# A change to a kernel

A Trainium2 kernel in raw Bass. Each change is traced through the code before it is run; then its result is given, and at the end why.

## The inputs

The reference program's inputs, by name, type and shape:

~~~text
x: float32 [16, 128, 256]
ctx_2048: float32 [16, 128, 256]
pos_BxS2: int32 [16, 128]
itok_BxS_4096_4607: int32 [16, 128]
L0_attn_wq: float32 [256, 256]
L0_attn_bq: float32 [256]
L0_attn_wk: float32 [256, 256]
L0_attn_bk: float32 [256]
L0_attn_wv: float32 [256, 256]
L0_attn_bv: float32 [256]
L0_attn_wo: float32 [256, 256]
L0_attn_bo: float32 [256]
L0_xattn_ssm_kernel: float32 [16, 256]
L0_xattn_D: float32 [16]
L0_ffn_gate_w: float32 [8, 256]
L0_ffn_w13: float32 [8, 512, 256]
L0_ffn_w2: float32 [8, 256, 256]
L0_ffn_sw1: float32 [256, 256]
L0_ffn_sw2: float32 [256, 256]
L0_ffn_sw3: float32 [256, 256]
L0_ffn_expert_bias: float32 [8]
L1_attn_Wq: float32 [256, 256]
L1_attn_Wk: float32 [256, 256]
L1_attn_Wv: float32 [256, 256]
L1_attn_Wo: float32 [256, 256]
L1_xattn_Wq: float32 [2048, 256]
L1_xattn_Wk: float32 [512, 256]
L1_xattn_Wv: float32 [512, 256]
L1_xattn_Wo: float32 [256, 2048]
L1_xattn_q_norm_w: float32 [128]
L1_xattn_k_norm_w: float32 [128]
L1_ffn_gate_w: float32 [16, 256]
L1_ffn_expert_gate_up: float32 [16, 352, 256]
L1_ffn_expert_down: float32 [16, 256, 176]
L1_ffn_shared_gate_up: float32 [1408, 256]
L1_ffn_shared_down: float32 [256, 704]
L1_ffn_shared_gate_vec: float32 [1, 256]
~~~

## The kernel

This version passes the check below. Parts that the changes do not touch are left out, as marked.

~~~python
from contextlib import ExitStack
import numpy as np
import concourse.bass as bass
from concourse import mybir
F32 = mybir.dt.float32
BF16 = mybir.dt.bfloat16
I32 = mybir.dt.int32
U32 = mybir.dt.uint32
ALU = mybir.AluOpType
ACT = mybir.ActivationFunctionType
AX = mybir.AxisListType
P = 128
NB = 16
D = 256
KC = D // P
NH = 16
LN_EPS = 1e-5
class Chain:
    def __init__(self, eng, sem, per, first=0):
        self.eng, self.sem, self.per, self.first = eng, sem, per, first
# ... lines 21 to 31 left out
        self.sem = ctx.enter_context(nc.semaphore(name + "_loaded"))
# ... lines 33 to 85 left out
    def sem(name):
        made.append(nc.alloc_semaphore(prefix + "_" + name))
        return made[-1]
# ... lines 89 to 97 left out
def layer_norm_stats(nc, link, r, stats, mv, ve, fence):
    link(nc.vector.bn_stats(stats[:, :], r))
    nc.vector.sem_inc(fence, 1)
    link(nc.vector.bn_aggr(mv[:, :], stats[:, :]))
    return nc.vector.tensor_scalar(ve[:, :], mv[:, 1:2], LN_EPS, None, ALU.add)
class ZeroRows:
    def __init__(self, nc, ctx, name, dram, rows, n):
        self.sem = ctx.enter_context(nc.semaphore(name + "_zeroed"))
# ... lines 106 to 110 left out
class Sorted:
# ... lines 112 to 125 left out
    def mark(self, nc, link, iota, idxf, between=None):
# ... lines 127 to 131 left out
        with nc.allow_low_precision(reason="the sums are 0 or 1"):
            link(nc.vector.tensor_reduce(self.mask[:, 4:4 + NB, :], self.oh.rearrange("p k b e -> p b e k"), AX.X, ALU.add))
# ... lines 134 to 144 left out
    def place(self, nc, link, ps_rank, ps_count, between=None):
# ... lines 146 to 149 left out
        for i, d in enumerate(self.steps):
# ... lines 151 to 158 left out
        link(nc.vector.tensor_reduce(self.slot.rearrange("p k b -> p (k b)"), self.slots.rearrange("p k b e -> p (k b) e"), AX.X, ALU.add))
        return nc.vector.tensor_copy(self.slot_u[:], self.slot[:])
    def experts(self, nc, link, number):
        E, T = self.E, self.T
        link(nc.vector.tensor_tensor(self.past[:], number[0:1, 0:T].unsqueeze(2).to_broadcast([1, T, E]),
                                     self.upto[0:1, :].unsqueeze(1).to_broadcast([1, T, E]), ALU.is_ge))
        link(nc.vector.tensor_reduce(self.expf[:], self.past[:], AX.X, ALU.add))
# ... lines 166 to 170 left out
def mx_scales(nc, link, v, amax, scale, inv):
    link(nc.vector.tensor_reduce(amax, v, AX.X, ALU.max, apply_absolute_value=True))
# ... lines 173 to 182 left out
def attention_stage(nc, g, name, w, biases, causal, to_conv, ahead, mxw=None):
    HD = D // NH
    X, ident = g["X"], g["ident"]
    with ExitStack() as ctx:
        sb = lambda n, s, dt=F32: ctx.enter_context(nc.sbuf_tensor(f"{name}_{n}", s, dt))
        sem = stage_semaphores(nc, ctx, name)
# ... lines 189 to 201 left out
        sums = [sb(f"sums{u}", [P, NH]) for u in range(2)]
# ... lines 203 to 209 left out
        stats, mv, ve, rstd = sb("stats", [P, 6]), sb("mv", [P, 2]), sb("ve", [P, 1]), sb("rstd", [P, 1])
# ... lines 211 to 223 left out
        ve_ready, rstd_ready, xn_ready, x_out = sem("ve_ready"), sem("rstd_ready"), sem("xn_ready"), sem("x_out")
        nT_done, nT_in, zeros_set = sem("nT_done"), sem("nT_in"), sem("zeros_set")
        dback, fence = sem("dve_back"), sem("fence")
        PG = NH // 4
        GROUPS = (0, 2, 1, 3)
# ... lines 229 to 238 left out
        with nc.Block() as block:
            @block.sync
            def _(sp):
                def row(b):
                    sp.wait_ge(xT_done, b)
                    sp.dma_start(xs[:], X[:, b, :]).then_inc(xs_in, 16)
# ... lines 245 to 266 left out
            def _(pe):
                pe.wait_ge(w.sem, w.total)
                pe.wait_ge(zeros_set, 1)
                def x_transposed(b):
                    pe.wait_ge(xs_in, 16 * b + 16)
                    pe.wait_ge(v_in, b)
                    for c in range(KC):
                        m = nc.tensor.transpose(ps_xv[:, 0, c * P:(c + 1) * P], xs[:, c * P:(c + 1) * P], ident[:])
                    m.then_inc(xT_done, 1)
                def project(b):
# ... lines 277 to 280 left out
                    for i, k in enumerate(("wq", "wk")):
# ... lines 282 to 304 left out
                def probs_transposed(b, i):
# ... lines 306 to 308 left out
                    for e in range(4):
                        m = nc.tensor.transpose(pT_bank[i % 2][:, e, :], prob[:, 4 * GROUPS[i] + e, :], ident[:])
# ... lines 311 to 325 left out
                def sums_transposed(b):
                    pe.wait_ge(spread_ready, b + 1)
                    for c in range(KC):
                        m = nc.tensor.transpose(ps_o[:, 1, c, :], spread[:, 8 * c:8 * c + 8, :].rearrange("p h d -> p (h d)"), ident[:])
# ... lines 330 to 338 left out
                def result_transposed(b, u):
# ... lines 340 to 342 left out
                    for c in range(KC):
                        m = nc.tensor.transpose(ps_o[:, 1, c, :], xn[u][:, c * P:(c + 1) * P], ident[:])
# ... lines 345 to 373 left out
            def _(act):
# ... lines 375 to 381 left out
                def queries(b):
                    act.wait_ge(qk_done, b + 1)
                    act.wait_ge(s_done, b)
                    for c in range(KC):
                        if biases:
                            m = nc.scalar.activation(qT[:, c, :], ps_qk[:, 0, c, :], ACT.Identity, bias=bqs[:, c:c + 1],
# ... lines 388 to 391 left out
                def exps(b, u, i):
# ... lines 393 to 395 left out
                    for e in range(4):
                        h, bank, at = 4 * GROUPS[i] + e, r + e // 2, 2 * c + e % 2
                        m = nc.scalar.activation(prob[:, h, :], ps_s[:, bank, at, :], ACT.Exp,
                                                 bias=nmax[:, bank, at:at + 1], accum_out=sums[u][:, h:h + 1])
# ... lines 400 to 438 left out
            def _(dve):
# ... lines 440 to 449 left out
                cb = Chain(dve, dback, 2)
# ... lines 451 to 475 left out
                def row_max(b):
                    dve.wait_ge(s_done, b + 1)
                    for i in range(2):
                        nc.vector.tensor_reduce(nmax[:, 2 * i:2 * i + 2], ps_s[:, 2 * i:2 * i + 2], AX.X, ALU.max,
                                                negate=True).then_inc(max_ready, 1)
                def reciprocals(b, u):
                    dve.wait_ge(p_ready, PG * b + PG)
                    dve.wait_ge(spread_ready, b)
                    nc.vector.reciprocal(rec[:], sums[u][:]).then_inc(rec_ready, 1)
# ... lines 485 to 489 left out
                def result(b, u):
                    cb.start(b)
                    dve.wait_ge(y_done, b + 1)
                    nc.vector.tensor_tensor(res[:], ps_y[:, 0, :], X[:, b, :], ALU.add).then_inc(y_read, 1)
                    dve.wait_ge(y_read, b + 1)
                    layer_norm_stats(nc, cb.link, res[:], stats, mv, ve, fence).then_inc(ve_ready, 1)
                    dve.wait_ge(rstd_ready, b + 1)
                    if to_conv:
                        dve.wait_ge(nT_done, count(b - 1))
                        nc.vector.tensor_scalar(xn[u][:], res[:], mv[:, 0:1], rstd[:, 0:1], ALU.subtract,
                                                ALU.mult).then_inc(xn_ready, 1)
                    nc.vector.tensor_scalar(X[:, b, :], res[:], mv[:, 0:1], rstd[:, 0:1], ALU.subtract,
                                            ALU.mult).then_inc(x_out, 1)
                    dve.wait_ge(x_out, b + 1)
                    cb.end()
# ... lines 505 to 537 left out
            def _(pool):
# ... lines 539 to 550 left out
                def period(k, u, has):
# ... lines 552 to 557 left out
                    if has(-1):
                        pool.wait_ge(ve_ready, k)
                        nc.gpsimd.tensor_tensor(rstd[:, 0:1], ve[:, 0:1], g["mhalf"][:, 0:1], ALU.pow).then_inc(rstd_ready, 1)
                periods(pool, period, *span)
def conv_stage(nc, g, w, th):
    H, I = 16, 8
    N = I * I * NB
    X, ident, QT, xT, gate = g["X"], g["ident"], g["QT"], g["xT"], w["gate"]
    with ExitStack() as ctx:
        sb = lambda n, s, dt=F32: ctx.enter_context(nc.sbuf_tensor(f"conv_{n}", s, dt))
        sem = stage_semaphores(nc, ctx, "conv")
# ... lines 569 to 574 left out
        res, mv, ve, rstd = ([sb(f"{n}{u}", shape) for u in range(2)] for n, shape in (
            ("res", [P, D]), ("mv", [P, 2]), ("ve", [P, 1]), ("rstd", [P, 1])))
        stats = sb("stats", [P, 6])
# ... lines 578 to 585 left out
        ve_ready, rstd_ready, x_out, chain = sem("ve_ready"), sem("rstd_ready"), sem("x_out"), sem("dve_steps")
        fence = sem("fence")
        rT_done, xT_in, l_done = sem("rT_done"), sem("xT_in"), sem("l_done")
        with nc.Block() as block:
            @block.gpsimd
            def _(pool):
# ... lines 592 to 602 left out
                def row(b, u):
                    pool.wait_ge(ve_ready, b + 1)
                    pool.wait_ge(x_out, count(b - 1))
                    nc.gpsimd.tensor_tensor(rstd[u][:, 0:1], ve[u][:, 0:1], g["mhalf"][:, 0:1], ALU.pow).then_inc(rstd_ready, 1)
                rounds2(pool, row, nothing)
            @block.tensor
            def _(pe):
# ... lines 610 to 624 left out
                def row(b, u):
                    pe.wait_ge(res_in, count(b - 1))
                    for c in range(KC):
                        m = nc.tensor.transpose(yT[u][:, c * P:(c + 1) * P], outT[:, c, b, :], ident[:])
                    m.then_inc(oT_done, 1)
                def route(b, u):
                    pe.wait_ge(x_out, b + 1)
                    pe.wait_ge(xT_in, count(b - 1))
                    for c in range(KC):
                        m = nc.tensor.transpose(rT[u][:, c, :], X[:, b, c * P:(c + 1) * P], ident[:])
# ... lines 635 to 661 left out
            def _(dve):
                dve.wait_ge(w.sem, w.total)
                cr = Chain(dve, chain, 2)
                def head_pair(k):
                    for u in range(2):
# ... lines 667 to 672 left out
                        for c in range(KC):
                            dve.wait_ge(y_read, 2 * h + c + 1)
                            nc.vector.tensor_reduce(outT[:, c, :, bass.ds(h * I, I)].rearrange("p b j -> p j b"), prod[c][:],
                                                    AX.X, ALU.add).then_inc(out_ready, 1)
                each(dve, head_pair, H // 2)
                def front(b, u):
                    cr.start(b)
                    dve.wait_ge(oT_done, b + 1)
                    nc.vector.tensor_tensor(res[u][:], yT[u], X[:, b, :], ALU.add).then_inc(res_in, 1)
                    dve.wait_ge(res_in, b + 1)
                    dve.wait_ge(rstd_ready, count(b - 1))
                    layer_norm_stats(nc, cr.link, res[u][:], stats, mv[u], ve[u], fence).then_inc(ve_ready, 1)
                    cr.end()
                def back(b, u):
                    dve.wait_ge(rstd_ready, b + 1)
                    nc.vector.tensor_scalar(X[:, b, :], res[u][:], mv[u][:, 0:1], rstd[u][:, 0:1], ALU.subtract,
# ... lines 689 to 697 left out
def mx_limits(nc, link, v, amax, least, most):
    link(nc.vector.tensor_reduce(amax, v, AX.X, ALU.max, apply_absolute_value=True))
# ... lines 700 to 711 left out
def sparse_mx_stage(nc, g, w, th, q, w13q, w2q, pos_dram, cos_t, sin_t, marks_dram, zeroed, xbuf, ybuf, ahead):
    E, K, F = MXE, MXK, D
    QROWS, NPAIR = 2, NB // 2
    FIRST, DEPTH, GAP = 8, 8, 5
    T, G = 4, MXTILES // 4
    NX = QROWS * K * D // MXBL
    X, ident, ident_b = g["X"], g["ident"], g["ident_b"]
    with ExitStack() as ctx:
        sb = lambda n, s, dt=F32: ctx.enter_context(nc.sbuf_tensor(f"mx_{n}", s, dt))
        bank = [ctx.enter_context(nc.psum_tensor(f"mx_bank{i}", [P, 512], F32)) for i in (0, 1, 4, 5, 6, 7)]
        bank16 = [ctx.enter_context(nc.psum_tensor(f"mx_half{i}", [P, 8, P], BF16)) for i in range(2)]
        sem = stage_semaphores(nc, ctx, "mx")
        sw13, sw2, ebias = w["sw13"], w["sw2"], w["ebias"]
        xT = g["xT"]
        acc = xT.rearrange("p b c s -> p b (c s)")
# ... lines 727 to 747 left out
        got = [a[:, K * i:K * (i + 1), :] for a in hv + hm for i in range(T // K)]
        stats, mv, ve, rstd = sb("stats", [P, 6]), sb("mv", [P, NB, 2]), sb("ve", [P, NB]), sb("rstd", [P, NB])
        ps_rank = bank[3][:, 0:NB * E].rearrange("p (b e) -> p b e", e=E)
        ps_count = bank[2][:, 0:E]
        ps_t = bank[0][:, 0:F].rearrange("p (c s) -> p c s", c=F // P)
        ps_sy = bank[1][:, 0:D]
        ps_h = [bank[i] for i in (4, 5, 0, 1)]
        ps_x, ps_q = bank16
        ps_y = [bank[2 + u].rearrange("p (t d) -> p t d", t=2) for u in range(2)]
# ... lines 757 to 761 left out
        up_done, ssilu, sh_ready, sT_done, sT_in, sy_done, acc_ready = (
            sem("up_done"), sem("ssilu"), sem("sh_ready"), sem("sT_done"), sem("sT_in"), sem("sy_done"), sem("acc_ready"))
# ... lines 764 to 769 left out
        got_in = [sem(f"got_in{i}") for i in range(DEPTH)]
        sums, ve_ready, rstd_ready, x_out, dback, fence = (
            sem("sums"), sem("ve_ready"), sem("rstd_ready"), sem("x_out"), sem("dve_back"), sem("fence"))
# ... lines 773 to 783 left out
        with nc.Block() as block:
            @block.sync
            def _(sp):
# ... lines 787 to 799 left out
                def values(b):
                    sp.dma_start(got[b % DEPTH][:], ybuf[MXSPARE + b * P * K:MXSPARE + (b + 1) * P * K, :].rearrange(
                        "(p k) d -> p k d", k=K)).then_inc(got_in[b % DEPTH], 16)
# ... lines 803 to 805 left out
                for b in range(NB):
                    if b >= DEPTH:
                        sp.wait_ge(sums, K * (b - DEPTH + 1))
                    values(b)
            @block.tensor
            def _(pe):
# ... lines 812 to 823 left out
                def shared_transposed(r):
                    pe.wait_ge(sh_ready, r + 1)
                    for c in range(F // P):
                        m = nc.tensor.transpose(ps_t[:, c, :], sh[r % 2][:, c * P:(c + 1) * P], ident[:])
                    m.then_inc(sT_done, 1)
                def shared_down(r):
                    pe.wait_ge(sT_in, r + 1)
                    pe.wait_ge(acc_ready, r)
# ... lines 832 to 892 left out
                shared_rows(0, FIRST)
                pe.wait_ge(wt_in, WG)
                pe.wait_ge(map_ready, 1)
                pe.wait_ge(sh_ready, FIRST)
                pe.wait_ge(acc_ready, FIRST)
                all_groups()
                pe.wait_ge(h_ready, MXTILES)
                shared_rows(FIRST, NB)
            @block.scalar
            def _(act):
# ... lines 903 to 906 left out
                def tables():
                    act.wait_ge(angles_ready, 1)
                    nc.scalar.activation(cosv, cosv, ACT.Sin, bias=quarter[:, 0:1], scale=-1.0)
# ... lines 910 to 918 left out
                def weighted(i):
                    act.wait_ge(topn_ready, 1)
                    act.wait_ge(xq_ready, count(i - 1))
                    for r in range(QROWS):
                        b = QROWS * i + r
                        for k in range(K):
                            m = nc.scalar.activation(xv[i % 2][:, r, k, :], X[:, b, :], ACT.Copy, scale=topn[:, k, b:b + 1])
# ... lines 926 to 948 left out
                for i in range(NPAIR + 1):
                    if i < NPAIR:
                        weighted(i)
                    if i < FIRST:
# ... lines 953 to 956 left out
                for r in range(FIRST, NB + 1):
                    if r < NB:
                        shared_silu(r)
                    if r > FIRST:
# ... lines 961 to 963 left out
            def _(dve):
# ... lines 965 to 999 left out
                ch.link(nc.vector.tensor_reduce(top.rearrange("p k b -> p (k b)"), order.slots.rearrange("p k b e -> p (k b) e"), AX.X, ALU.add))
# ... lines 1001 to 1026 left out
                def accumulate(r):
                    dve.wait_ge(sy_done, r + 1)
                    nc.vector.tensor_tensor(acc[:, r, :], ps_sy, X[:, r, :], ALU.add).then_inc(acc_ready, 1)
# ... lines 1030 to 1057 left out
                cb = Chain(dve, dback, 2 * NB)
                def combine(b):
                    dve.wait_ge(acc_ready, b + 1)
                    dve.wait_ge(got_in[b % DEPTH], 16 * (b // DEPTH + 1))
                    for k in range(K):
                        nc.vector.tensor_tensor(acc[:, b, :], acc[:, b, :], got[b % DEPTH][:, k, :], ALU.add).then_inc(sums, 1)
                        dve.wait_ge(sums, K * b + k + 1)
                    layer_norm_stats(nc, cb.link, acc[:, b, :], stats, mv[:, b, :], ve[:, b:b + 1], fence).then_inc(ve_ready, 1)
                def normalise(b):
                    dve.wait_ge(rstd_ready, b + 1)
                    nc.vector.tensor_scalar(X[:, b, :], acc[:, b, :], mv[:, b, 0:1], rstd[:, b:b + 1], ALU.subtract,
                                            ALU.mult).then_inc(x_out, 1)
                for i in range(NPAIR):
                    shared_hidden(i)
                    quantise(i)
                    if i:
                        accumulate(i - 1)
                accumulate(FIRST - 1)
                dve.wait_ge(xq_ready, NPAIR)
# ... lines 1077 to 1079 left out
                cb.start(0)
                done = 0
                for r in range(FIRST, NB):
                    shared_hidden(r)
                    if r - FIRST + GAP < 8:
                        angles(r - FIRST + GAP)
                    if r > FIRST:
                        accumulate(r - 1)
# ... lines 1088 to 1092 left out
                accumulate(NB - 1)
# ... lines 1094 to 1097 left out
                cb.end()
                dve.wait_ge(x_out, NB)
            @block.gpsimd
            def _(pool):
# ... lines 1102 to 1124 left out
                for b in range(NB):
                    pool.wait_ge(ve_ready, b + 1)
                    nc.gpsimd.tensor_tensor(rstd[:, b:b + 1], ve[:, b:b + 1], g["mhalf"][:, 0:1], ALU.pow).then_inc(rstd_ready, 1)
# ... lines 1128 to 1152 left out
def cross_stage(nc, g, w, ctx_rows, cos_t, sin_t, ahead):
    H, KH, HD, HF = 16, 4, RHD, RHD // 2
    REP, NG, NT, NP_ = H // KH, KH, 2, H // 2
    EPS, SCALE = 1e-6, float(np.float32(1.0) / np.sqrt(np.float32(HD)))
    X, ident = g["X"], g["ident"]
    with ExitStack() as ctx:
# ... lines 1159 to 1174 left out
        mx, nb, sums, rsum = sb("mx", [P, H]), sb("nb", [P, H]), sb("sums", [P, H]), sb("rsum", [P, H])
# ... lines 1176 to 1178 left out
        stats, mv, ve, rstd = sb("stats", [P, 6]), sb("mv", [P, 2]), sb("ve", [P, 1]), sb("rstd", [P, 1])
# ... lines 1180 to 1185 left out
        sem = stage_semaphores(nc, ctx, "x")
        S = {n: sem(n) for n in (
# ... lines 1188 to 1190 left out
            "ve_ready", "rstd_ready", "x_out", "fence", "max_ready", "dve_back", "pool_front", "ns_ready", "rsum_ready")}
        with nc.Block() as block:
            @block.sync
            def _(sp):
                def row(b):
                    sp.wait_ge(S["xT_done"], b)
                    sp.dma_start(xs[:], X[:, b, :]).then_inc(S["xs_in"], 16)
# ... lines 1198 to 1204 left out
            def _(pe):
                pe.wait_ge(w.sem, w.total)
                def project(bank, x, w):
                    for kc in range(KC):
                        m = nc.tensor.matmul(F[bank].rearrange("p r d -> p (r d)"), x[:, kc, :], w[:, kc, :],
                                             start=kc == 0, stop=kc == KC - 1)
                    return m
                def keys_transposed(b, i):
                    pe.wait_ge(S["k_ready"], NT * b + i + 1)
                    for h in range(KH):
                        m = nc.tensor.transpose(F[i][:, h, :], kr[i][:, h, :], ident[:])
# ... lines 1216 to 1218 left out
                def queries_transposed(b, j):
                    pe.wait_ge(S["q_ready"], NG * b + j + 1)
                    for h in range(REP):
                        m = nc.tensor.transpose(F[QBANK[j]][:, h, :], qr[:, j, h, :], ident[:])
                    m.then_inc(S["qT_done"], 1)
                def front(b, u, i):
                    if i == 0:
                        pe.wait_ge(S["xs_in"], 16 * b + 16)
                        pe.wait_ge(S["qT_in"], NG * b)
                        for c in range(KC):
                            m = nc.tensor.transpose(F[0][:, c, :], xs[:, c * P:(c + 1) * P], ident[:])
# ... lines 1230 to 1257 left out
                def probs_transposed(b, i):
# ... lines 1259 to 1262 left out
                    for e in range(2):
                        for kt in range(NT):
                            m = nc.tensor.transpose(ps_p[:, kt, e, :], prob[i % 2][:, e, kt * P:(kt + 1) * P], ident[:])
# ... lines 1266 to 1299 left out
            def _(act):
# ... lines 1301 to 1330 left out
                def exps(b, u, i):
                    act.wait_ge(S["nb_ready"], NP_ * b + i + 1)
                    act.wait_ge(S["pT_done"], count(NP_ * b + i - 1))
                    for e in range(2):
                        h = 2 * i + e
                        m = nc.scalar.activation(prob[i % 2][:, e, :], ps_s[i % 2][:, e, :], ACT.Exp, bias=nb[:, h:h + 1],
                                                 scale=rs[u][:, h:h + 1], accum_out=sums[:, h:h + 1])
# ... lines 1338 to 1368 left out
            def _(dve):
# ... lines 1370 to 1372 left out
                cb = Chain(dve, S["dve_back"], 2)
                def own_part(bank, which, own_, ss, sq):
                    nc.vector.tensor_reduce(ss, sq, AX.X, ALU.add)
                    nc.vector.tensor_tensor(own_[:], bank[:], tabs[:, which, 0, :].unsqueeze(1).to_broadcast([P, REP, HD]), ALU.mult)
                def other_part(bank, which, other_):
                    for lo, hi in ((0, HF), (HF, 0)):
                        m = nc.vector.tensor_tensor(other_[:, :, lo:lo + HF], bank[:, :, hi:hi + HF],
# ... lines 1380 to 1420 left out
                def row_max(b, u, i):
# ... lines 1422 to 1425 left out
                    nc.vector.tensor_reduce(mx[:, hs], ps_s[i % 2][:], AX.X, ALU.max).then_inc(S["max_ready"], 1)
                    dve.wait_ge(S["max_ready"], NP_ * b + i + 1)
                    nc.vector.scalar_tensor_tensor(nb[:, hs], mx[:, hs], -1.0, rs[u][:, hs], ALU.mult, ALU.mult).then_inc(S["nb_ready"], 1)
                def normalise(b, i):
                    dve.wait_ge(S["exp_ready"], NP_ * b + i + 1)
                    nc.vector.reciprocal(rsum[:, 2 * i:2 * i + 2], sums[:, 2 * i:2 * i + 2]).then_inc(S["rsum_ready"], 1)
# ... lines 1432 to 1436 left out
                def take_output(b):
                    dve.wait_ge(S["y_done"], b + 1)
                    nc.vector.tensor_tensor(res[:], ps_y, X[:, b, :], ALU.add).then_inc(S["y_read"], 1)
                def result(b):
                    cb.start(b)
                    dve.wait_ge(S["y_read"], b + 1)
                    layer_norm_stats(nc, cb.link, res[:], stats, mv, ve, S["fence"]).then_inc(S["ve_ready"], 1)
                    cb.end()
                    dve.wait_ge(S["rstd_ready"], b + 1)
                    nc.vector.tensor_scalar(X[:, b, :], res[:], mv[:, 0:1], rstd[:, 0:1], ALU.subtract,
# ... lines 1447 to 1472 left out
            def _(pool):
# ... lines 1474 to 1478 left out
                def front(b, u, i):
                    if i == 0:
                        pool.wait_ge(S["ns_ready"], 1)
                        pool.wait_ge(S["q_mean"], b)
                        for which, (norm, tok) in enumerate(((0, 1), (1, 0), (1, 1))):
                            for k, (weights, table) in enumerate(((nw, cos_t), (ns, sin_t))):
                                m = nc.gpsimd.tensor_tensor(tabs[:, which, k, :].rearrange("p (a f) -> p a f", a=2),
                                                            weights[:, norm, :].rearrange("p (a f) -> p a f", a=2),
                                                            table[:, b, tok, :].unsqueeze(1).to_broadcast([P, 2, HF]), ALU.mult)
                        m.then_inc(S["tabs_ready"], 1)
                    if i == 1:
                        cp.start(b)
                        for t_ in range(NT):
                            pool.wait_ge(S["k_mean"], NT * b + t_ + 1)
                            pool.wait_ge(S["kT_done"], count(NT * b + t_ - 1))
                            nc.gpsimd.tensor_tensor(rk[t_][:], ssk[t_][:], g["mhalf"][:, 0:1].to_broadcast([P, KH]), ALU.pow)
                            cp.link(nc.gpsimd.tensor_tensor(kr[t_][:], own[t_][:], other[t_][:], ALU.add))
                            nc.gpsimd.tensor_tensor(kr[t_][:], kr[t_][:], bcast(rk[t_][:, :], HD), ALU.mult).then_inc(S["k_ready"], 1)
                        cp.end()
                    if i in (3, 4, 5, 6):
                        add_queries(b, i - 3)
                    if i == 6:
                        pool.wait_ge(S["q_mean"], b + 1)
                        pool.wait_ge(S["rs_ready"], b)
                        nc.gpsimd.tensor_tensor(rq[:], ssq[:], g["mhalf"][:, 0:1].to_broadcast([P, H]), ALU.pow).then_inc(S["rq_ready"], 1)
                def deviation(b):
                    pool.wait_ge(S["ve_ready"], b + 1)
                    nc.gpsimd.tensor_tensor(rstd[:, 0:1], ve[:, 0:1], g["mhalf"][:, 0:1], ALU.pow).then_inc(S["rstd_ready"], 1)
                def slot(b, u, i, has):
                    if i == 0 and has(-1):
                        deviation(b - 1)
                    if has(1):
                        front(b + 1, 1 - u, i)
                for i in range(NP_):
                    front(0, 0, i)
                woven(pool, slot)
                deviation(NB - 1)
RE, RK = 16, 4
FI = 176
FH = FI // 2
SE = 704 // FI
TILES = (NB * P * RK + RE * (P - 1)) // P
XW = D + 2
SPARE = TILES * P
# ... lines 1523 to 1530 stand in the diff
        sb = lambda n, s, dt=F32: ctx.enter_context(nc.sbuf_tensor(f"m_{n}", s, dt))
        bank = [ctx.enter_context(nc.psum_tensor(f"m_bank{i}", [P, 512], F32)) for i in range(8)]
        sem = stage_semaphores(nc, ctx, "m")
        gw, wsg, wsd, weg, wed = w_sh["gate"], w_sh["gu"], w_sh["down"], w_ex["gu"], w_ex["down"]
        xT = g["xT"]
        acc = xT.rearrange("p b c s -> p b (c s)")
        lg, mx, th, sig = sb("lg", [P, NB, RE]), sb("mx", [P, NB]), sb("th", [P, NB]), sb("sig", [P, NB])
        pr, m8, idx, idxf = sb("pr", [P, NB, RE]), sb("m8", [P, NB, 8]), sb("idx", [P, NB, 8], U32), sb("idxf", [P, NB, 8])
        tops, tags = sb("tops", [P, NB]), sb("tags", [P, RK, NB, 2])
        order = Sorted(sb, RE, RK, TILES)
        expert, slot_u = order.expert, order.slot_u
        sls, hs, hTs = [sb(f"sls{u}", [P, FI]) for u in range(2)], [sb(f"hs{u}", [P, HID]) for u in range(2)], sb("hTs", [P, NCH, P])
        xs = [sb(f"xs{i}", [P, XW]) for i in range(NYB)]
        xTt, sl, h, hT = ([sb(f"{n}{u}", shape) for u in range(2)] for n, shape in (
            ("xTt", [P, KC, P]), ("sl", [P, FI]), ("h", [P, FI]), ("hT", [FH, 2, P])))
        ysb, place_u = [sb(f"ysb{i}", [P, D]) for i in range(NYB)], sb("place_u", [P, TILES], U32)
        marks = sb("marks", [P, RK * NB + TILES])
        place, spare = marks[:, 0:RK * NB].rearrange("p (k b) -> p k b", k=RK), marks[:, RK * NB:]
        room = Room(weg.rearrange("p c e f -> p (c e f)"))
        got = [room.take([P, 2 * RK, D]).rearrange("p (r k) d -> p r k d", r=2) for i in range(DEPTH)]
        stats, mv, ve, rstd = sb("stats", [P, 2, 6]), sb("mv", [P, NB, 2]), sb("ve", [P, NB]), sb("rstd", [P, NB])
        ps_q = [bank[u].rearrange("p (r c s) -> p r c s", r=QROWS, c=KC) for u in range(2)]
        ps_l = bank[2][:, 0:NB * (RE + 1)].rearrange("p (b e) -> p b e", e=RE + 1)
        ps_rank = bank[3][:, 0:NB * RE].rearrange("p (b e) -> p b e", e=RE)
        ps_count = bank[7][:, 0:RE]
        ps_t = [bank[u].rearrange("p (i s) -> p i s", s=P) for u in range(2)]
# ... lines 1557 to 1562 stand in the diff
        up_done, ssilu, hs_ready, sT_done, sT_in, sy_done, acc_ready = (
            sem("up_done"), sem("ssilu"), sem("hs_ready"), sem("sT_done"), sem("sT_in"), sem("sy_done"), sem("acc_ready"))
        scattered = [sem(f"scattered{half}") for half in range(2)]
        marks_in, marked, place_ready = sem("marks_in"), sem("marked"), sem("place_ready")
        xs_in, y_stored = [sem(f"xs_in{i}") for i in range(NYB)], [sem(f"y_stored{i}") for i in range(NYB)]
# ... lines 1568 to 1577 stand in the diff
            hi = (TILES - 4) // 4
            for k in range(-lead, 4):
                peeled(k)
            with eng.Fori(1, hi) as j:
                for v in range(4):
                    period(j, v, lambda i: True)
            for k in range(4 * hi, TILES + lag):
                peeled(k)
        with nc.Block() as block:
            @block.sync
            def _(sp):
                sp.dma_start(marks[:], marks_dram).then_inc(marks_in, 16)
                w_ex.fetch(sp)
                for half in range(2):
                    sp.wait_ge(scattered[half], 16 * RK * NB // 2)
                def load(j, v, has):
                    k = 4 * j + v
                    if not isinstance(k, int) or k >= NYB:
                        sp.wait_ge(h_ready, k - NYB + 1)
                    sp.dma_start(xs[v][:], xbuf[bass.ds(k * P, P), :]).then_inc(xs_in[v], 16)
                def values(i):
                    sp.dma_start(got[i % DEPTH][:], ybuf[SPARE + 2 * i * P * RK:SPARE + 2 * (i + 1) * P * RK, :].rearrange(
                        "(r p k) d -> p r k d", r=2, k=RK)).then_inc(got_in[i % DEPTH], 16)
                def store(b):
                    sp.wait_ge(x_out, b + 1)
                    sp.dma_start(out[b], X[:, b, :]).then_inc(stored, 16)
                tile_periods(sp, load, 0, 0)
                for i in range(NYB):
                    sp.wait_ge(y_stored[i], 16 * ((TILES + NYB - 1 - i) // NYB))
                for i in range(NPAIR):
                    if i >= DEPTH:
                        sp.wait_ge(sums, RK * (i - DEPTH + 1))
                    values(i)
                for b in range(NB):
                    store(b)
                sp.wait_ge(stored, 16 * NB)
            @block.tensor
            def _(pe):
                pe.wait_ge(w_sh.sem, w_sh.total)
                def rows_transposed(i):
                    pe.wait_ge(qT_in, count(i - 1))
                    for r in range(QROWS):
                        for c in range(KC):
                            m = nc.tensor.transpose(ps_q[i % 2][:, r, c, :], X[:, QROWS * i + r, c * P:(c + 1) * P], ident[:])
# ... lines 1622 to 1631 left out
                def shared_up(r, e):
                    pe.wait_ge(hs_ready, count(SE * r + e - 1))
# ... lines 1634 to 1636 left out
                def shared_transposed(r, u):
                    pe.wait_ge(hs_ready, SE * r + (3 if u == 0 else SE))
                    pe.wait_ge(sT_in, count(2 * (r - 1) + u + 1))
                    for i in range(4 * u, min(4 * u + 4, NCH)):
                        n = LASTK if i == NCH - 1 else P
                        m = nc.tensor.transpose(ps_t[u][0:n, i % 4, :], hs[r % 2][:, i * P:i * P + n], ident[:])
                    m.then_inc(sT_done, 1)
                def shared_down(r, u):
                    pe.wait_ge(sT_in, 2 * r + u + 1)
                    if u == 0:
                        pe.wait_ge(acc_ready, r)
# ... lines 1648 to 1652 left out
                def shared_rows(lo, hi, after):
                    for r in range(lo, hi + 1):
                        for e in range(SE):
# ... lines 1656 to 1663 left out
                def tokens_transposed(k):
# ... lines 1665 to 1667 left out
                    for c in range(KC):
                        m = nc.tensor.transpose(ps_x[u][:, c, :], xs[k % NYB][:, c * P:(c + 1) * P], ident[:])
                    m.then_inc(xT_done, 1)
                def hidden_transposed(k):
# ... lines 1672 to 1674 left out
                    for i in range(2):
                        m = nc.tensor.transpose(ps_t[u][0:FH, i, :], h[u][:, i * FH:(i + 1) * FH], ident[:])
# ... lines 1677 to 1683 left out
                                             start=kc == 0, stop=kc == KC - 1)
                    m.then_inc(h_done, 1)
                def tile_down(k, e):
                    u = k % 2
                    pe.wait_ge(hT_in, k + 1)
                    pe.wait_ge(y_read, count(k - 1))
                    for i in range(2):
                        m = nc.tensor.matmul(ps_y[u], hT[u][:, i, :], wed[:, bass.ds(e, 1), i, :].rearrange("p a d -> p (a d)"),
                                             start=i == 0, stop=i == 1)
                    m.then_inc(y_done, 1)
                def all_tiles():
                    e = dict(enumerate(expert_numbers(nc, "moe", expert, 0, 4, RE - 1)))
                    tokens_transposed(0)
                    for k in range(TILES + 1):
                        if k + 1 < TILES:
                            tokens_transposed(k + 1)
                        if k:
                            hidden_transposed(k - 1)
                        if k < TILES:
                            tile_up(k, e[k])
                        if k % 4 == 2 and k + 2 < TILES:
                            n = min(4, TILES - k - 2)
                            e.update(zip(range(k + 2, k + 2 + n), expert_numbers(nc, "moe", expert, k + 2, n, RE - 1)))
                        if k:
                            tile_down(k - 1, e.pop(k - 1))
                rows_transposed(0)
                rows_transposed(1)
                for i in range(NPAIR):
                    logits(i)
                    if i + 2 < NPAIR:
                        rows_transposed(i + 2)
                def route_between(r, e):
                    if r == 1 and e == 0:
                        ranks()
                shared_rows(0, FIRST, route_between)
                pe.wait_ge(map_ready, 1)
                pe.wait_ge(w_ex.sem, w_ex.total)
                pe.wait_ge(acc_ready, FIRST)
# ... lines 1722 to 1727 stand in the diff
                    act.wait_ge(qT_done, i + 1)
                    nc.scalar.copy(xT[:, QROWS * i:QROWS * i + QROWS], ps_q[i % 2][:]).then_inc(qT_in, 1)
                act.wait_ge(lg_ready, 1)
                nc.scalar.activation(pr[:], lg[:], ACT.Exp)
                nc.scalar.activation(th[:].unsqueeze(2), ps_l[:, :, RE:RE + 1], ACT.Tanh, scale=0.5).then_inc(exp_ready, 1)
                def shared_silu(r, e):
                    n = SE * r + e
                    act.wait_ge(up_done, n + 1)
                    act.wait_ge(hs_ready, count(n - 1))
                    nc.scalar.activation(sls[e % 2][:], ps_h[e % 2][:, 0:FI], ACT.Silu).then_inc(ssilu, 1)
                def shared_in(r, u):
                    act.wait_ge(sT_done, 2 * r + u + 1)
                    act.wait_ge(sy_done, r)
                    if u == 0:
                        m = nc.scalar.copy(hTs[:, 0:4, :], ps_t[0][:])
                    else:
                        nc.scalar.copy(hTs[:, 4, :], ps_t[1][:, 0, :])
                        m = nc.scalar.copy(hTs[0:LASTK, 5, :], ps_t[1][0:LASTK, 1, :])
                    m.then_inc(sT_in, 1)
                def normalise(i):
                    for b in (2 * i, 2 * i + 1):
                        act.wait_ge(rstd_ready, b + 1)
                        nc.scalar.activation(minus[:, b:b + 1], mv[:, b, 0:1], ACT.Copy, scale=-1.0).then_inc(shifted, 1)
# ... lines 1751 to 1757 stand in the diff
                        for e in range(SE):
                            if r < hi:
                                shared_silu(r, e)
                            if r > lo and e < 2:
                                shared_in(r - 1, e)
                            if back and e == 2 and r > lo + 1:
                                normalise(r - lo - 2)
                def tile_period(j, v, has):
                    k, u = 4 * j + v, v % 2
                    if has(1):
                        act.wait_ge(xT_done, k + 2)
                        if has(-1):
                            act.wait_ge(h_done, k)
                        nc.scalar.copy(xTt[1 - u][:], ps_x[1 - u][:]).then_inc(xT_in, 1)
                    if has(-1):
                        act.wait_ge(hT_done, k)
                        if has(-3):
                            act.wait_ge(y_done, k - 2)
                        nc.scalar.copy(hT[1 - u][:], ps_t[1 - u][0:FH, 0:2, :]).then_inc(hT_in, 1)
                    if has(0):
                        act.wait_ge(h_done, k + 1)
                        if has(-2):
                            act.wait_ge(h_ready, k - 1)
                        nc.scalar.activation(sl[u][:], ps_h[u][:, 0:FI], ACT.Silu).then_inc(silu_ready, 1)
                shared_rows(0, FIRST)
                tile_periods(act, tile_period, 1, 1)
                shared_rows(FIRST, NB, back=True)
                for i in range(NB - FIRST - 1, NPAIR):
                    normalise(i)
            @block.vector
            def _(dve):
                def shared_hidden(r, e):
                    n = SE * r + e
                    if e == 0:
                        dve.wait_ge(sT_done, count(2 * (r - 1)))
                    dve.wait_ge(ssilu, n + 1)
                    nc.vector.tensor_tensor(hs[r % 2][:, e * FI:(e + 1) * FI], ps_h[e % 2][:, FI:2 * FI], sls[e % 2][:],
# ... lines 1795 to 1798 left out
                dve.wait_ge(l_done, NPAIR)
                ch.link(nc.vector.tensor_reduce(mx[:], ps_l[:, :, 0:RE], AX.X, ALU.max))
                nc.vector.tensor_tensor(lg[:], ps_l[:, :, 0:RE], bcast(mx[:, :], RE), ALU.subtract).then_inc(lg_ready, 1)
                dve.wait_ge(exp_ready, 1)
                ch.link(nc.vector.tensor_reduce(tops[:], pr[:], AX.X, ALU.add))
# ... lines 1804 to 1818 left out
                ch.link(nc.vector.tensor_reduce(tops[:], m8[:, :, 0:RK], AX.X, ALU.add))
                ch.link(nc.vector.reciprocal(tops[:], tops[:]))
                ch.link(nc.vector.tensor_tensor(tags[:, :, :, 1:2].rearrange("p k b o -> p b (k o)"), m8[:, :, 0:RK], bcast(tops[:, :], RK), ALU.mult))
                shared_hidden(1, 0)
                dve.wait_ge(rank_done, 1)
                order.place(nc, ch.link, ps_rank, ps_count, between=lambda i: shared_hidden(1, 1)).then_inc(slots_ready, 1)
                shared_hidden(1, 2)
                shared_hidden(1, 3)
                def accumulate(r):
                    dve.wait_ge(sy_done, r + 1)
                    nc.vector.scalar_tensor_tensor(acc[:, r, :], ps_y[0], sig[:, r:r + 1], X[:, r, :], ALU.mult,
                                                   ALU.add).then_inc(acc_ready, 1)
                def tile_period(j, v, has):
                    k, u = 4 * j + v, v % 2
                    if has(0):
                        dve.wait_ge(silu_ready, k + 1)
                        if has(-2):
                            dve.wait_ge(hT_done, k - 1)
                        nc.vector.scalar_tensor_tensor(h[u][:], ps_h[u][:, FI:2 * FI], xs[v][:, D + 1:XW], sl[u][:], ALU.mult,
                                                       ALU.mult).then_inc(h_ready, 1)
                    if has(1):
                        dve.wait_ge(xs_in[(v + 1) % NYB], 16 * (j + (v + 1) // NYB + 1))
                        nc.vector.tensor_tensor(place_u[:, bass.ds(k + 1, 1)], xs[(v + 1) % NYB][:, D:D + 1], spare[:, bass.ds(k + 1, 1)],
                                                ALU.max).then_inc(place_ready, 1)
                    if has(-1):
                        dve.wait_ge(y_done, k)
                        if has(-5):
                            dve.wait_ge(y_stored[(v - 1) % NYB], 16 * (j + (v - 1) // NYB))
                        nc.vector.tensor_copy(ysb[(v - 1) % NYB][:], ps_y[1 - u]).then_inc(y_read, 1)
                cb = Chain(dve, dback, 2 * NB)
                cb.start(0)
                def add(i, k):
                    both = acc[:, 2 * i:2 * i + 2, :]
                    if k == 0:
                        dve.wait_ge(acc_ready, 2 * i + 2)
                        dve.wait_ge(got_in[i % DEPTH], 16 * (i // DEPTH + 1))
                    else:
                        dve.wait_ge(sums, RK * i + k)
                    nc.vector.tensor_tensor(both, both, got[i % DEPTH][:, :, k, :], ALU.add).then_inc(sums, 1)
# ... lines 1858 to 1865 stand in the diff
                        shared_hidden(r, e)
                    accumulate(r - 1)
                    if r == 2:
                        order.experts(nc, ch.link, g["number"]).then_inc(map_ready, 1)
                        ch.end()
                accumulate(FIRST - 1)
                tile_periods(dve, tile_period, 1, 1)
                for r in range(FIRST, NB):
                    for e in range(SE):
                        shared_hidden(r, e)
                        if e == 0 and r > FIRST + 1:
                            accumulate(r - 2)
                        n = SE * (r - FIRST) + e - LAG
                        if n >= 0:
                            add(n // RK, n % RK)
# ... lines 1881 to 1892 stand in the diff
                pool.wait_ge(slots_ready, 1)
                pool.wait_ge(zeroed.sem, zeroed.total)
                for k in range(RK):
                    for half in range(2):
                        rows = slice(half * NB // 2, (half + 1) * NB // 2)
                        if k:
                            pool.wait_ge(scattered[half], 16 * k * NB // 2)
                        nc.gpsimd.tensor_copy(XA[:, rows, D:XW], tags[:, k, rows, :]).then_inc(marked, 1)
                        pool.wait_ge(marked, 2 * k + half + 1)
                        for b in range(NB)[rows]:
                            nc.gpsimd.indirect_dma_start(xbuf, bass.IndirectOffsetOnAxis(ap=slot_u[:, k, b:b + 1], axis=0),
                                                         XA[:, b, :], None).then_inc(scattered[half], 16)
                def deviation(b):
                    pool.wait_ge(ve_ready, b + 1)
                    nc.gpsimd.tensor_tensor(rstd[:, b:b + 1], ve[:, b:b + 1], g["mhalf"][:, 0:1], ALU.pow).then_inc(rstd_ready, 1)
                for k in range(TILES):
                    pool.wait_ge(place_ready, k + 1)
                    pool.wait_ge(y_read, k + 1)
                    nc.gpsimd.indirect_dma_start(ybuf, bass.IndirectOffsetOnAxis(ap=place_u[:, k:k + 1], axis=0),
                                                 ysb[k % NYB][:], None).then_inc(y_stored[k % NYB], 16)
                for b in range(NB):
                    deviation(b)
def build(nc, t, out):
    with ExitStack() as ctx:
        g = {}
        sb = lambda n, s, dt=F32: ctx.enter_context(nc.sbuf_tensor(n, s, dt))
        for n, s in (("XA", [P, NB, XW]), ("ident", [P, P]), ("half", [P, 2]), ("causal", [P, P]), ("mhalf", [P, 1]), ("iota", [P, NH]),
                     ("tri", [P, P]), ("number", [P, TILES]), ("zero", [P, 4 * MXW])):
            g[n] = sb(n, s)
        g["X"] = g["XA"][:, :, 0:D]
        for n in ("ident_b", "tri_b", "ones_b"):
            g[n] = sb(n, [P, P], BF16)
        g["freq_dram"] = t["c_freq"]
        started, stored = ctx.enter_context(nc.semaphore("started")), ctx.enter_context(nc.semaphore("stored"))
        mxq = sb("mxq", [P, WG, WROWS * D], BF16)
        g["xT"], th = sb("xT", [P, NB, KC, P]), sb("th", [P, NB, MXE])
        scratch = {n: nc.dram_tensor(n, (rows * P, width), dt, kind="Internal").ap() for n, rows, width, dt in (
            ("mx_in", MXTILES, MXW, BF16), ("mx_out", MXTILES + MXK * NB, D, F32), ("moe_in", TILES + 1, XW, F32), ("moe_out", TILES + RK * NB, D, F32))}
        zero_mx = ZeroRows(nc, ctx, "mx", scratch["mx_in"], g["zero"][:].bitcast(BF16), MXTILES // 8)
        zero_moe = ZeroRows(nc, ctx, "moe", scratch["moe_in"], g["zero"][:, 0:4 * XW], (TILES + 1) // 4)
        with ExitStack() as part:
# ... lines 1934 to 1946 left out
            g["QT"] = part.enter_context(nc.sbuf_tensor("QT", [P, KC, NB, P], F32))
            with nc.Block() as block:
                @block.sync
                def _(sp):
                    sp.dma_start(taps[:], t["kern"]).then_inc(taps_in, 16)
                    sp.dma_start(d_tap[:], t["D"]).then_inc(taps_in, 16)
                    sp.dma_start(g["X"][:], t["x"].rearrange("b s d -> s b d")).then_inc(started, 16)
                    for n in ("ident", "half", "causal", "mhalf", "iota", "tri", "number"):
# ... lines 1955 to 1962 left out
                def _(dve):
# ... lines 1964 to 1969 left out
                    nc.vector.tensor_copy(g["ident_b"][:], g["ident"][:]).then_inc(stored, 1)
# ... lines 1971 to 1985 left out
        with ExitStack() as outer:
            room = Room(mxq.rearrange("p g k -> p (g k)").bitcast(F32))
            w_sh = Loads(nc, outer, "w_sh", {
                "gate": ([P, KC, RE + 1], t["L1_ffn_gate"]),
                "gu": ([P, KC, SE, 2 * FI], t["L1_ffn_shared_gu"]), "down": ([P, -(-SE * FI // P), D], t["L1_ffn_shared_down"])},
# ... lines 1991 to 2005 left out
def kernel(**inputs):
# ... lines 2007 to 2034 left out
    h["L1_ffn_shared_gu"] = a["L1_ffn_shared_gate_up"].reshape(2, SE, FI, KC, P).transpose(4, 3, 1, 0, 2).reshape(P, KC, SE, 2 * FI)
# ... lines 2036 to 2047 left out
    h["c_marks"] = np.concatenate([SPARE + RK * token + k for k in range(RK)] + [np.arange(TILES)[None, :] * P + p[:, None]],
# ... lines 2049 to 2062 left out
~~~

## The check

Each version is built for the chip and then run in the instruction-level simulator with its race detector on. The run must end, and the outputs must be finite and agree with the reference within bounds. A version can fail by a data race, a semaphore race, a deadlock, NaN or inf, wrong values, a read of memory that it has not written, or a refusal by the build. The simulator fills memory that was never written with NaN and refuses most reads of bytes that still belong to an earlier tile.

## Change 1, to the kernel above

~~~diff
--- before.py
+++ after.py
@@ -1523,8 +1523,9 @@
 def sparse_moe_stage(nc, g, w_sh, w_ex, marks_dram, zeroed, xbuf, ybuf, out):
     HID = SE * FI
     NCH, LASTK = -(-HID // P), HID % P
-    FIRST = 13
+    FIRST = 12
     QROWS, NPAIR = 2, NB // 2
+    SPLIT = NPAIR // 2
     DEPTH, NYB, LAG = 5, 4, 3
     X, XA, ident = g["X"], g["XA"], g["ident"]
     with ExitStack() as ctx:
@@ -1557,6 +1558,7 @@
         ps_x = [bank[2 + u][:, 0:D].rearrange("p (c s) -> p c s", c=KC) for u in range(2)]
         ps_h = [bank[4 + u][:, 0:2 * FI] for u in range(2)]
         ps_y = [bank[6 + u][:, 0:D] for u in range(2)]
+        ps_sum = {2 * SPLIT + n: bank[b][:, 0:D] for n, b in enumerate((2, 3, 7, 4, 5, 0, 1, 6))}
         qT_done, qT_in, l_done, lg_ready, exp_ready = sem("qT_done"), sem("qT_in"), sem("l_done"), sem("lg_ready"), sem("exp_ready")
         mask_ready, rank_done, slots_ready, map_ready, steps = (
             sem("mask_ready"), sem("rank_done"), sem("slots_ready"), sem("map_ready"), sem("dve_route"))
@@ -1568,10 +1570,12 @@
         xT_done, xT_in, h_done, silu_ready, h_ready = sem("xT_done"), sem("xT_in"), sem("h_done"), sem("silu_ready"), sem("h_ready")
         hT_done, hT_in, y_done, y_read = sem("hT_done"), sem("hT_in"), sem("y_done"), sem("y_read")
         got_in = [sem(f"got_in{i}") for i in range(DEPTH)]
-        sums = sem("sums")
+        sums, bank_sums = sem("sums"), sem("bank_sums")
         shift, minus, shifted = sb("shift", [P, NB]), sb("minus", [P, NB]), sem("shifted")
         ve_ready, rstd_ready, x_out, dback, fence, stored = (
             sem("ve_ready"), sem("rstd_ready"), sem("x_out"), sem("dve_back"), sem("fence"), sem("stored"))
+        def summed(b):
+            return acc[:, b, :] if b < 2 * SPLIT else ps_sum[b]
         def tile_periods(eng, period, lead, lag):
             def peeled(k):
                 period(k // 4, k % 4, lambda i: 0 <= k + i < TILES)
@@ -1722,6 +1726,15 @@
                 all_tiles()
                 pe.wait_ge(y_read, TILES)
                 shared_rows(FIRST, NB, lambda r, e: None)
+                for b in range(2 * SPLIT, NB):
+                    i = b // 2
+                    pe.wait_ge(got_in[i % DEPTH], 16 * (i // DEPTH + 1))
+                    if b == NB - 1:
+                        pe.wait_ge(acc_ready, NB)
+                    for k in range(RK):
+                        nc.tensor.matmul(ps_sum[b], ident[:], got[i % DEPTH][:, b % 2, k, :], start=k == 0, stop=False)
+                    pe.wait_ge(acc_ready, b + 1)
+                    nc.tensor.matmul(ps_sum[b], ident[:], acc[:, b, :], start=False, stop=True).then_inc(bank_sums, 1)
             @block.scalar
             def _(act):
                 for i in range(NPAIR):
@@ -1751,7 +1764,7 @@
                         act.wait_ge(shifted, 2 * b + 1)
                         nc.scalar.activation(shift[:, b:b + 1], minus[:, b:b + 1], ACT.Copy, scale=rstd[:, b:b + 1]).then_inc(shifted, 1)
                         act.wait_ge(shifted, 2 * b + 2)
-                        nc.scalar.activation(X[:, b, :], acc[:, b, :], ACT.Identity, bias=shift[:, b:b + 1],
+                        nc.scalar.activation(X[:, b, :], summed(b), ACT.Identity, bias=shift[:, b:b + 1],
                                              scale=rstd[:, b:b + 1]).then_inc(x_out, 1)
                 def shared_rows(lo, hi, back=False):
                     for r in range(lo, hi + 1):
@@ -1858,8 +1871,11 @@
                 def statistics(i):
                     for u in range(2):
                         b = 2 * i + u
-                        dve.wait_ge(sums, RK * (i + 1))
-                        layer_norm_stats(nc, cb.link, acc[:, b, :], stats[:, u, :], mv[:, b, :], ve[:, b:b + 1], fence).then_inc(ve_ready, 1)
+                        if i < SPLIT:
+                            dve.wait_ge(sums, RK * (i + 1))
+                        else:
+                            dve.wait_ge(bank_sums, b - 2 * SPLIT + 1)
+                        layer_norm_stats(nc, cb.link, summed(b), stats[:, u, :], mv[:, b, :], ve[:, b:b + 1], fence).then_inc(ve_ready, 1)
                 accumulate(0)
                 for r in range(2, FIRST):
                     for e in range(SE):
@@ -1881,12 +1897,13 @@
                             if n % RK == RK - 1:
                                 statistics(n // RK)
                 accumulate(NB - 2)
-                for n in range(SE * (NB - FIRST) - LAG, RK * NPAIR):
-                    if n == RK * (NPAIR - 1):
-                        accumulate(NB - 1)
+                for n in range(SE * (NB - FIRST) - LAG, RK * SPLIT):
                     add(n // RK, n % RK)
                     if n % RK == RK - 1:
                         statistics(n // RK)
+                accumulate(NB - 1)
+                for i in range(SPLIT, NPAIR):
+                    statistics(i)
                 cb.end()
             @block.gpsimd
             def _(pool):
~~~

### Trace

1. The hunks in order.
- Constants: `FIRST` 13→12, new `SPLIT = 4`.
- `ps_sum`: rows b=8..15 get columns 0:256 of banks 2,3,7,4,5,0,1,6.
- New semaphore `bank_sums`; `summed(b)` picks `acc[:, b, :]` for b<8, else `ps_sum[b]`.
- PE: new closing loop, b=8..15, four identity matmuls from `got` and one from `acc`.
- ACT: `normalise` reads `summed(b)`.
- DVE `statistics`: waits on `sums` for i<4, on `bank_sums` above, and reads `summed(b)`.
- DVE tail: adds stop at n=15, then `accumulate(NB - 1)`, then statistics 4..7.

2. `FIRST` = 12 on DVE. Is every row accumulated once, in order? The front loop runs r=2..11 with `accumulate(r - 1)`, so rows 1..10, and `accumulate(FIRST - 1)` gives 11. In the back loop `r > FIRST + 1` gives 12 at r=14 and 13 at r=15, then 14, then 15. `acc_ready` ends at 16. PE's `acc_ready, FIRST` wait needs 12, which exists before the tile phase. Row 12 writes `hs[0]`, and `shared_hidden(12,0)` waits `sT_done` for count(22), the transposes through row 10. Closed.

3. DVE adds. With SE=4, n = 4*(r-12)+e-3 runs from -3 (r=12,e=0) to 12 (r=15,e=3). The tail is range(13,16): n=13,14,15. Pairs 0..3 get exactly four adds each; `sums` ends at 16. `statistics` fires at n=3,7,11,15, for i=0..3, then 4..7 explicitly. That is 16 row statistics with two links each, matching `Chain(dve, dback, 2 * NB)` = 32.

4. Does anything wait for `sums` above 16? SP: `sums, RK * (i - DEPTH + 1)` gives 4, 8, 12 for i=5,6,7. `add` waits at most 4*3+3=15. `statistics(3)` waits 16. Nothing higher.

5. ACT schedule. `shared_rows(12,16,back=True)` calls `normalise(r - lo - 2)` at e=2 for r=14,15,16: i=0,1,2. The remainder is range(3,8). Can it block DVE? `normalise(0)` sits after `shared_silu(14,2)` and needs statistics(0), at n=3, DVE slot r=13,e=2, earlier than any hidden that needs a later silu. `normalise(1)` after silu(15,2) needs n=7, slot r=14,e=2. `normalise(2)` at r=16 needs n=11, slot r=15,e=2, and both `shared_in(15,·)` come before it. No cycle.

6. `got` slots. Pairs 4,5,6,7 land in slots 4,0,1,2. The PE waits are `got_in[4]`≥16, `got_in[0]`≥32, `got_in[1]`≥32, `got_in[2]`≥32. The refill of slot 0 is issued at `sums`≥4, after add(0,3) completes; slots 1 and 2 follow at 8 and 12. No load follows pairs 5..7 into those slots, so PE reads need no release. Each wait asks for the full 16 of the newest load; earlier loads on that semaphore had been consumed by DVE before the next was issued. The Trainium skill's DMA page warns about two DMAs in flight sharing one semaphore; the `sums` wait keeps them apart. Closed.

7. Which accesses of each bank precede the PE write?
- Bank 2 (b=8), bank 3 (b=9): last users are the `ps_x` copies by ACT. `y_read, TILES` on PE follows the whole tile chain, including `xT_in`. The older `ps_l` and `ps_rank` uses lie before the tiles.
- Bank 7 (b=10): `ps_y[1]`, read by the DVE `tensor_copy` that increments `y_read`; covered.
- Banks 4 and 5 (b=11,12): `ps_h`, read by `shared_silu(15,·)` and `shared_hidden(15,·)`. `shared_transposed(15,1)` waits `hs_ready` 4*15+4=64, which is every hidden, and each hidden waited on its silu through `ssilu`.
- Banks 0 and 1 (b=13,14): `ps_t`, read by `shared_in(15,0/1)`. `shared_down(15,u)` waits `sT_in` 31 and 32. For u=1 the increment is on the second ACT copy; the PSUM page describes the ScalarE queue as strict FIFO, so the first copy precedes it.
- Bank 6 (b=15): `ps_y[0]`, read by `accumulate(15)`. The guard `if b == NB - 1: pe.wait_ge(acc_ready, NB)` stands before the first matmul.

The body of PE `shared_rows` is partly left out; it is unchanged and its calls are fixed by the totals that DVE and ACT wait for.

8. Deadlock around the PE loop? For b=8 PE needs `got_in[4]`, issued without a `sums` wait, after all `y_stored`. For b=10 it needs `sums`≥4, for b=12 8, for b=14 12: all DVE adds that do not wait on `bank_sums`. `acc_ready` 15 comes from `accumulate(14)`, before the tail adds. For b=15, `acc_ready` 16 comes from `accumulate(NB - 1)`, which DVE issues before `statistics(4)`, its first `bank_sums` wait. `accumulate(15)` waits `sy_done` 16, from `shared_rows`, already issued on PE before the loop. No cycle.

9. Matmul values. `lhsT=ident` [128,128] and moving `got[...][:, b % 2, k, :]` [128,256] give out = got. Parity b%2 matches the `r` axis, since row b=2i+u. The first matmul starts, three continue, and the `acc` one stops. `acc[:, b, :]` holds the shared part plus X, as before. Could bits from another group interfere? Each row owns a bank, 1 KiB of its 2 KiB; `start=k == 0` clears the bank's bits before the group, and no other group opens there. All operands are fp32 in SBUF. An identity product would spread a NaN across partitions, but every `ybuf` row from SPARE on was already summed into finite outputs by the earlier version.

10. `acc[:, b, :]` on PE: written by `accumulate(b)`, read after `acc_ready, b + 1`. For b≥8 no `add` touches it, and nothing writes it afterwards. DVE adds on rows 0..7 are disjoint. Closed.

11. Readers of `ps_sum`. DVE `bn_stats` waits `bank_sums` b-7: 1 for b=8, 5 for b=12, 8 for b=15. The increment is on the last matmul itself, and matmuls complete in program order. PE is then writing another bank. Do ACT and DVE collide on a bank? ACT waits `rstd_ready` b+1; Pool waited `ve_ready` b+1; that increment follows the linked `bn_aggr`, which follows the linked `bn_stats`. The internals of `link` are left out, but `bn_aggr` consumes `stats`, so the link must cover completion. ACT reads only after DVE is finished with that bank. One PSUM tensor input per DVE instruction, 256 fp32 elements, is legal.

12. X rows. ACT writes X[:, b] after `accumulate(b)` has read it, ordered for b≥8 by `acc_ready` → PE → `bank_sums` → `ve_ready` → `rstd_ready`. SP stores after `x_out`. `stats[:, u, :]` reuse stays within DVE's linked chain. One more semaphore is small growth; the total is not formable from the printed lines.

13. Weighing. No fault was found. The riskiest new access is the b=15 group into bank 6, which `accumulate(15)` reads; `pe.wait_ge(acc_ready, NB)` ahead of its first matmul closes it, and placing `accumulate(NB - 1)` before `statistics(4)` prevents the matching deadlock. The forecast is a pass, with residual doubt on unseen helper lines.

Verdict before the run: it passes the check (chance of passing: 88 in 100).

### Result

The version passed the check. It also gave the right result on a Trainium2 chip.

## Why change 1 passed

A near version failed with a data race:

~~~text
PsumBankConflict: PSUM bank conflict (core 0): Activation READ(m_bank2) and the earlier DVE READ(m_bank2) both use PSUM bank 2, partitions 0-31, and nothing orders them: the earlier instruction is DVE instruction #2746 and engine Activation is only synchronized with DVE instructions through #2745.
Prior Instruction I-14447 : DVE BNStats wait:S[m_bank_sums]>=1 out=[dt.float32@m_stats_set+6:[[12, 128], [1, 6]]] in=[dt.float32@m_bank2_set+256:[[512, 128], [1, 256]]]  update:S[m_dve_back]++1
[cut]
~~~

From that version to this one:

~~~diff
--- before.py
+++ after.py
@@ -1559,5 +1559,5 @@
         ps_h = [bank[4 + u][:, 0:2 * FI] for u in range(2)]
         ps_y = [bank[6 + u][:, 0:D] for u in range(2)]
-        ps_sum = {SPLIT + n: bank[b].rearrange("p (r d) -> p r d", r=2) for n, b in enumerate((2, 3, 7, 4))}
+        ps_sum = {2 * SPLIT + n: bank[b][:, 0:D] for n, b in enumerate((2, 3, 7, 4, 5, 0, 1, 6))}
         qT_done, qT_in, l_done, lg_ready, exp_ready = sem("qT_done"), sem("qT_in"), sem("l_done"), sem("lg_ready"), sem("exp_ready")
         mask_ready, rank_done, slots_ready, map_ready, steps = (
@@ -1576,5 +1576,5 @@
             sem("ve_ready"), sem("rstd_ready"), sem("x_out"), sem("dve_back"), sem("fence"), sem("stored"))
         def summed(b):
-            return acc[:, b, :] if b < 2 * SPLIT else ps_sum[b // 2][:, b % 2, :]
+            return acc[:, b, :] if b < 2 * SPLIT else ps_sum[b]
         def tile_periods(eng, period, lead, lag):
             def peeled(k):
@@ -1727,10 +1727,13 @@
                 pe.wait_ge(y_read, TILES)
                 shared_rows(FIRST, NB, lambda r, e: None)
-                for i in range(SPLIT, NPAIR):
+                for b in range(2 * SPLIT, NB):
+                    i = b // 2
                     pe.wait_ge(got_in[i % DEPTH], 16 * (i // DEPTH + 1))
+                    if b == NB - 1:
+                        pe.wait_ge(acc_ready, NB)
                     for k in range(RK):
-                        m = nc.tensor.matmul(ps_sum[i], ident[:], got[i % DEPTH][:, :, k, :], start=k == 0, stop=False)
-                    pe.wait_ge(acc_ready, 2 * i + 2)
-                    nc.tensor.matmul(ps_sum[i], ident[:], acc[:, 2 * i:2 * i + 2, :], start=False, stop=True).then_inc(bank_sums, 1)
+                        nc.tensor.matmul(ps_sum[b], ident[:], got[i % DEPTH][:, b % 2, k, :], start=k == 0, stop=False)
+                    pe.wait_ge(acc_ready, b + 1)
+                    nc.tensor.matmul(ps_sum[b], ident[:], acc[:, b, :], start=False, stop=True).then_inc(bank_sums, 1)
             @block.scalar
             def _(act):
@@ -1872,5 +1875,5 @@
                             dve.wait_ge(sums, RK * (i + 1))
                         else:
-                            dve.wait_ge(bank_sums, i - SPLIT + 1)
+                            dve.wait_ge(bank_sums, b - 2 * SPLIT + 1)
                         layer_norm_stats(nc, cb.link, summed(b), stats[:, u, :], mv[:, b, :], ve[:, b:b + 1], fence).then_inc(ve_ready, 1)
                 accumulate(0)
~~~

The fragile place is the pair of readers of a summed row. DVE `bn_stats` reads it, and later ACT `normalise` reads it, which needs only `rstd_ready` b+1. That count proves DVE finished row b, not row b+1.

The near version put both rows of a pair in one bank: `bank[b].rearrange("p (r d) -> p r d", r=2)`. Its message names DVE `BNStats` #2746 reading `m_bank2_set+256` with `m_stats_set+6`, so u=1, row 9. The other party is an ACT read of `m_bank2`, likely row 8 in `normalise`. ACT was synchronised only through #2745.

Here `bank[b][:, 0:D]`, over eight distinct banks, puts row 8 in bank 2 and row 9 in bank 3. The overlap that remains touches different banks. Within one row, `ve_ready`, Pool's `rstd` and `rstd_ready` put ACT after `bn_stats`.

Of the four banks that this version adds (5, 0, 1 and 6), the diff gives a new wait only to bank 6, which `accumulate(15)` reads as `ps_y[0]`; step 7 of the trace covers the other three by waits already in `shared_rows`. `pe.wait_ge(acc_ready, NB)` orders it before row 15's first matmul, and `accumulate(NB - 1)` is issued before the first `bank_sums` wait.

The deciding rule is in the message, and the PSUM page agrees: two engines on one bank and quadrant collide, even read against read at disjoint columns.

The trace in hindsight. The forecast was right. Step 11 decides it: ACT reads a bank "only after DVE is finished with that bank", true because step 9 gives each row its own bank. Step 13 ranks bank 6 as riskiest; the near run shows the ACT and DVE pair breaking when two rows share a bank. Step 7 rests on a partly omitted `shared_rows`, and step 11 on the omitted internals of `link`. The near message shows `BNStats` updating `m_dve_back`, and the pass settles both doubts for the simulator. The correct chip result is separate evidence, of the output only.

To carry over. When sums move from SBUF into PSUM and two engines read them row by row, check each bank for every row it holds: a semaphore count that proves one row finished does not order a later row in the same bank, even for two reads.
